# A change to a kernel

A Trainium2 kernel in Tile for eight cores. Each change is traced through the code before it is run; then its result is given, and at the end why.

## The inputs

From the reference program:

~~~python
kernel_name = 'mk_vit_tower_d1_tok_img768_r4_71fe2c'
~~~

The reference program's inputs, by name, type and shape, before any split over the cores:

~~~text
x: bfloat16 [16, 3, 128, 128]
L0_tok_patch_w: bfloat16 [192, 3, 16, 16]
L0_tok_patch_b: bfloat16 [192]
L0_tok_ln_g: bfloat16 [192]
L0_tok_ln_b: bfloat16 [192]
L0_tok_qkv_w: bfloat16 [192, 576]
L0_tok_qkv_b: bfloat16 [576]
L0_tok_proj_w: bfloat16 [192, 192]
L0_tok_proj_b: bfloat16 [192]
L0_tok_ff1_w: bfloat16 [192, 768]
L0_tok_ff1_b: bfloat16 [768]
L0_tok_ff2_w: bfloat16 [768, 192]
L0_tok_ff2_b: bfloat16 [192]
L0_attn_w_in: bfloat16 [576, 192]
L0_attn_w_out: bfloat16 [192, 192]
L0_ffn_w_fc: bfloat16 [768, 192]
L0_ffn_b_fc: bfloat16 [768]
L0_ffn_w_proj: bfloat16 [192, 768]
L0_ffn_b_proj: bfloat16 [192]
L0_ffn_alpha_e: bfloat16 [3]
L0_ffn_alpha_r: bfloat16 [3]
~~~

## The kernel

This version passes the check below.

~~~python
import numpy as np
from concourse import mybir
import concourse.bass as bass
F32 = mybir.dt.float32
BF = mybir.dt.bfloat16
F16 = mybir.dt.float16
I16 = mybir.dt.int16
ALU = mybir.AluOpType
ACT = mybir.ActivationFunctionType
AX = mybir.AxisListType
ET = mybir.EngineType
MAGIC = 12582912.0
O16 = 1536.0
D = 192
FF = 768
NLE = "natural_log_exp_and_others"
def input_shard_spec():
    return {"x": (("core_a", "core_b", "hbm"), None, None, None)}
def _tables():
    c = np.zeros((128, D + 6), np.float32)
    pos = np.arange(64, dtype=np.float32)[:, None]
    i = np.arange(D // 2, dtype=np.float32)[None, :]
    ang = pos / np.power(np.float32(10000.0), 2.0 * i / D)
    pe = np.zeros((64, D), np.float32)
    pe[:, 0::2] = np.sin(ang)
    pe[:, 1::2] = np.cos(ang)
    c[:64, :D] = pe
    c[64:, :D] = pe
    par = (np.arange(128) // 16) % 2
    o = D
    for q in range(2):
        m = (par == q).astype(np.float32)
        c[:, o + q] = m
        c[:, o + 2 + q] = -O16 * m
    c[:, o + 4] = 1e-5
    b = np.zeros((128, 32 + FF), np.float32)
    b[:64, 0:16] = 1.0
    b[64:, 16:32] = 1.0
    for j in range(3):
        for t in range(2):
            for p in range(2):
                u = 2 * j + t
                b[4 * j + 2 * t + p, 32 + u * 128 + p * 64 : 32 + u * 128 + p * 64 + 64] = -1.0
    m = np.zeros((64, D + FF), np.float32)
    h = np.arange(FF)
    e = np.arange(D)
    for base in (0, 32):
        for a, E in enumerate((96, 144, 192)):
            for k, R in enumerate((2, 3, 4)):
                r = base + a * 3 + k
                m[r, :D] = e < E
                m[r, D:] = h < R * E
    return c, b, m
def kernel(tc, ins, outs):
    nc = tc.nc
    with tc.manual_schedule(engines={ET.PE, ET.Activation, ET.DVE, ET.Pool}):
        _body(tc, nc, ins, outs[0])
def _body(tc, nc, ins, out):
    V, S, P, T, SY = nc.vector, nc.scalar, nc.gpsimd, nc.tensor, nc.sync
    cn, bn, mn = _tables()
    bfnp = mybir.dt.np(BF)
    itab = nc.inline_tensor(np.eye(128, dtype=np.float32).astype(bfnp), name="itab")
    ctab = nc.inline_tensor(cn, name="ctab")
    btab = nc.inline_tensor(bn.astype(bfnp), name="btab")
    mtab = nc.inline_tensor(mn.astype(bfnp), name="mtab")
    with (
        tc.sbuf_pool(name="w", bufs=1) as wp,
        tc.sbuf_pool(name="act", bufs=1) as ap,
        tc.psum_pool(name="psS", bufs=1) as psS,
        tc.psum_pool(name="psH", bufs=2) as psH,
        tc.psum_pool(name="psD", bufs=1) as psD,
        tc.psum_pool(name="psA", bufs=2) as psA,
    ):
        def sb(shape, dt, name):
            return ap.tile(list(shape), dt, name=name)
        def wt(shape, dt, name):
            return wp.tile(list(shape), dt, name=name)
        def pa(shape, dt=F32):
            return psA.tile(list(shape), dt, name="pa", tag="pa")
        def ph(shape=(128, 512), dt=F32):
            return psH.tile(list(shape), dt, name="hp", tag="hp")
        def pq(shape=(128, 3, 512), dt=F32):
            return psS.tile(list(shape), dt, name="sp", tag="sp")
        def ph2():
            ts = [ph(), ph()]
            return ts, (lambda u: ts[u // 3][:, (u % 3) * 128 : (u % 3) * 128 + 128])
        def flat(t_):
            return t_.rearrange("p a b -> p (a b)")
        def mm(o_, l, r, first, last=True):
            T.matmul(o_, lhsT=l, rhs=r, start=first, stop=last, skip_group_check=True)
        recvs = {}
        for k, n in (("c1", 4), ("c2", 1), ("c3", 1), ("c4", 2), ("c5", 2)):
            recvs[k] = sb([128, 32, n], F32, "recv_" + k)
        recv6 = sb([96, 8, 16], F32, "recv6")
        gath = sb([128, 2, 4, D], BF, "gath")
        idb = wt([128, 128], BF, "idb")
        S.dma_start(out=idb[:], in_=itab[:])
        S.preload_act_table_set(NLE)
        pw_nat = wt([96, 2, FF], BF, "pw_nat")
        pwin = ins["L0_tok_patch_w"].rearrange("(t p) c h w -> p t (c h w)", p=96)
        for t in range(2):
            SY.dma_start(out=pw_nat[:, t, :], in_=pwin[:, t, :])
        X = wt([96, 16, 128], BF, "X")
        xin = ins["x"].rearrange("b c (h p) w -> c p b h w", p=16)
        Xv = X[:].rearrange("(c p q) n w -> c p q n w", p=16, q=2)
        for k, (c, b, q) in enumerate([(c, b, q) for c in range(3) for b in range(2) for q in range(2)]):
            eng = P if k % 2 else (S if k in (0, 4) else SY)
            eng.dma_start(out=Xv[c, :, q, b * 8 : b * 8 + 8, 0:120], in_=xin[c, :, b, :, q * 8 : q * 8 + 120])
        rows = wt([1, 2048], BF, "rows")
        off = {}
        pos = 0
        def vec(pre, k):
            return ins["L0_" + pre + k][:].unsqueeze(0)
        def rowload(pre, k):
            nonlocal pos
            n = ins["L0_" + pre + k].shape[0]
            P.dma_start(out=rows[0:1, pos : pos + n], in_=vec(pre, k))
            off[k] = pos
            pos += n
        def row(k, a=0, n=None):
            return rows[0:1, off[k] + a : off[k] + a + n]
        def load(eng, src, shape, name, dt=BF):
            t_ = wt(shape, dt, name)
            eng.dma_start(out=t_[0 : src.shape[0]] if src.shape[0] != shape[0] else t_[:], in_=src)
            return t_
        def wsrc(key, pat, p):
            return ins[key].rearrange(pat, p=p)
        g_t = load(SY, ins["L0_tok_ln_g"][:].unsqueeze(0).to_broadcast([128, D]), [128, D], "g_t")
        lb_t = load(SY, ins["L0_tok_ln_b"][:].unsqueeze(0).to_broadcast([128, D]), [128, D], "lb_t")
        ct = load(SY, ctab[:], [128, cn.shape[1]], "ct", F32)
        ff1w = load(SY, wsrc("L0_tok_ff1_w", "(t p) f -> p t f", 96), [97, 2, FF], "ff1w")
        ff2w = load(SY, wsrc("L0_tok_ff2_w", "(t p) f -> p t f", 128), [128, 6, D], "ff2w")
        qkvw = load(SY, wsrc("L0_tok_qkv_w", "(t p) f -> p t f", 96), [97, 2, 3 * D], "qkvw")
        win = load(SY, wsrc("L0_attn_w_in", "(p t) f -> p t f", 96), [96, 6, D], "win")
        mt = load(SY, mtab[:], [64, mn.shape[1]], "mt")
        bt = load(SY, btab[:], [128, bn.shape[1]], "bt")
        wout = load(SY, wsrc("L0_attn_w_out", "(p t) f -> p t f", 96), [96, 2, D], "wout")
        projw = load(SY, wsrc("L0_tok_proj_w", "(t p) f -> p t f", 96), [97, 2, D], "projw")
        wfc = load(SY, wsrc("L0_ffn_w_fc", "(p t) f -> p t f", 128), [128, 6, D], "wfc")
        wpr = load(SY, wsrc("L0_ffn_w_proj", "(t p) f -> p t f", 96), [96, 2, FF], "wpr")
        rowload("tok_", "patch_b")
        P.dma_start(out=ff1w[96:97, 1, :], in_=vec("tok_", "ff1_b"))
        rowload("tok_", "ff2_b")
        P.dma_start(out=qkvw[96:97, 1, :], in_=vec("tok_", "qkv_b"))
        rowload("ffn_", "alpha_e")
        rowload("ffn_", "alpha_r")
        P.dma_start(out=projw[96:97, 1, :], in_=vec("tok_", "proj_b"))
        bfc = load(P, ins["L0_ffn_b_fc"].rearrange("(p t) -> p t", p=128), [128, 6], "bfc")
        rowload("ffn_", "b_proj")
        idf_t = wt([128, 128], F32, "idf")
        idf = idf_t[:]
        pe_t = ct[:, 0:D]
        o = D
        m01 = [ct[0:96, o + q : o + q + 1] for q in range(2)]
        mO = [ct[0:96, o + 2 + q : o + 3 + q] for q in range(2)]
        eps = ct[:, o + 4 : o + 5]
        oblk = bt[:, 0:32]
        dum = wt([128, 512], BF, "dum")
        V.memset(dum[:], 1.0)
        ones = wt([1, 128], BF, "ones")
        V.memset(ones[:], 1.0)
        vbd1 = sb([128, 2, D], BF, "vbd1")
        V.memset(vbd1[:], 0.0)
        vbd2 = sb([128, 2, D], BF, "vbd2")
        V.memset(vbd2[:], 0.0)
        cneg = wt([128, 128], F16, "cneg")
        V.memset(cneg[:], -O16)
        cneg_b = wt([128, 64], BF, "cneg_b")
        V.memset(cneg_b[:], -128.0)
        arow = wt([1, 64], F32, "arow")
        V.memset(arow[:], 0.0)
        one1 = wt([1, 1], F32, "one1")
        V.memset(one1[:], 1.0)
        ones64 = wt([64, 1], BF, "ones64")
        V.memset(ones64[:], 1.0)
        xt_tiles = {}
        for name in ("x0T", "yT", "c1T", "x1T", "zT", "z3T"):
            xt_tiles[name] = [sb([96, 128], BF, name + "0"), sb([97, 128], BF, name + "1")]
            if name != "zT":
                V.memset(xt_tiles[name][1][96:97, :], 1.0)
        nbig = wt([128, 1], F32, "nbig")
        V.memset(nbig[:], -1e30)
        mx = sb([128, 4], F32, "mx")
        V.memset(mx[:], 0.0)
        am4 = sb([128, 2], F32, "am4")
        V.memset(am4[:], 0.0)
        am5 = sb([128, 2], F32, "am5")
        V.memset(am5[:], 0.0)
        dps = psD.tile([128, 512], F32, name="dps")
        def warm(n, cols=512):
            for _ in range(n):
                T.matmul(dps[:, 0:cols], lhsT=dum[:, 0:128], rhs=dum[:, 0:cols], start=True, stop=True, skip_group_check=True)
        def copy_round(o_, src, scale, off_):
            S.activation(o_, src, ACT.Copy, bias=off_, scale=scale)
        def rstd_of(var, n, name):
            p = var.shape[0]
            ln_ = sb([p, n], F32, name + "_l")
            S.activation(ln_[:], var, ACT.Ln, bias=eps[0:p])
            rs = sb([p, n], F32, name + "_rs")
            S.activation(rs[:], ln_[:], ACT.Exp, scale=-0.5)
            return rs
        def ln_stats(src, name):
            st = sb([128, 6], F32, name + "_st")
            V.bn_stats(st[:], src)
            mv = sb([128, 2], F32, name + "_mv")
            V.bn_aggr(mv[:], st[:])
            return mv, rstd_of(mv[:, 1:2], 1, name)
        warm(6)
        pwT = wt([96, 8, D], BF, "pwT")
        pws = [wt([96, 8, 96], BF, f"pws{t}") for t in range(2)]
        pwv = pw_nat[:].rearrange("p t (m s) -> p t s m", s=8)
        V.tensor_copy(pws[0][:], pwv[:, 0])
        S.copy(pws[1][:], pwv[:, 1])
        xp = pq()[:, 0, 0:D]
        tps = [ph([96, 4, D], BF), ph([96, 2, D], BF), pa([96, 2, D], BF)]
        for s_ in range(8):
            tp, si = (tps[0], s_) if s_ < 4 else (tps[s_ // 2 - 1], s_ % 2)
            for t in range(2):
                T.transpose(tp[:, si, t * 96 : t * 96 + 96], pws[t][:, s_, :], idb[0:96, 0:96])
        V.tensor_copy(pwT[:, 0:4, :], tps[0][:])
        S.copy(pwT[:, 4:6, :], tps[1][:])
        V.tensor_copy(pwT[:, 6:8, :], tps[2][:])
        warm(2)
        for s_ in range(8):
            mm(xp, X[:, :, s_::16], pwT[:, s_, :], s_ == 0, False)
        mm(xp, ones[:], row("patch_b", 0, D), False)
        bpe = wt([128, D], F32, "bpe")
        V.tensor_tensor(bpe[:], lb_t[:], pe_t, ALU.add)
        mv, rs = ln_stats(xp, "ln1")
        S.preload_act_table(ACT.Gelu_apprx_tanh)
        xg = sb([128, D], F32, "xg")
        V.scalar_tensor_tensor(xg[:], xp, mv[:, 0:1], g_t[:], ALU.subtract, ALU.mult)
        x0b = sb([128, D], BF, "x0b")
        V.scalar_tensor_tensor(x0b[:], xg[:], rs[:], bpe[:], ALU.mult, ALU.add)
        def evac2(src, name, split=True):
            o_ = xt_tiles[name]
            V.tensor_copy(o_[0][:], src[0][:])
            (S.copy if split else V.tensor_copy)(o_[1][0:96, :], src[1][:])
            return o_
        def transpose_bf(src, name, split=True):
            tp = [pa([96, 128], BF) for t in range(2)]
            for t in range(2):
                T.transpose(tp[t][:], src[:, t * 96 : t * 96 + 96], idb[:])
            return evac2(tp, name, split)
        def ff_hidden(xT, w1, name):
            ts, at = ph2()
            hT = sb([128, 6, 128], BF, name)
            for f in range(6):
                fs = slice(f * 128, f * 128 + 128)
                for kk in range(2):
                    mm(at(f), w1[0 : 96 + kk, kk, fs], xT[kk][:], f % 3 == 0 and kk == 0, kk == 1)
            for i in range(2):
                S.activation(flat(hT[:, 3 * i : 3 * i + 3, :]), ts[i][:, 0:384], ACT.Gelu_apprx_tanh)
            return hT
        V.tensor_copy(idf, idb[:])
        warm(4)
        x0T = transpose_bf(x0b, "x0T", False)
        x0 = sb([128, D], F32, "x0")
        V.scalar_tensor_tensor(x0[:], xg[:], rs[:], bpe[:], ALU.mult, ALU.add)
        warm(1)
        h0 = ff_hidden(x0T, ff1w, "h0")
        warm(1)
        S.preload_act_table_set(NLE)
        cmx = ph
        def colmax(col, p, name):
            ps = cmx()[:, 0:128]
            T.transpose(ps[:, 0:p], col.to_broadcast([p, 128]), idf[0:p, 0:p])
            o_ = sb([128, 1], F32, name)
            jk = sb([128, p], F32, name + "_jk")
            V.tensor_scalar(jk[:], ps[:, 0:p], 1.0 / 127.0, 1e-8 / 127.0, ALU.mult, ALU.max, accum_out=o_[:])
            return o_
        ae = row("alpha_e", 0, 3).unsqueeze(2).to_broadcast([1, 3, 3])
        ar = row("alpha_r", 0, 3).unsqueeze(1).to_broadcast([1, 3, 3])
        wcol = [sb([96, 1], F32, f"wcol{i}") for i in range(2)]
        V.tensor_reduce(wcol[0][:], win[:], AX.XY, ALU.max, apply_absolute_value=True)
        for base in (0, 32):
            V.tensor_tensor(arow[:, base : base + 9].rearrange("p (a b) -> p a b", b=3), ae, ar, ALU.mult)
        yp = [pa([96, 128]) for t in range(2)]
        for t in range(2):
            mm(yp[t][:], row("ff2_b", t * 96, 96), ones[:], True, False)
        for f in range(6):
            for t in range(2):
                mm(yp[t][:], ff2w[:, f, t * 96 : t * 96 + 96], h0[:, f, :], False, f == 5)
        yT = evac2(yp, "yT")
        swi = colmax(wcol[0][:], 96, "swi")
        iwi = sb([128, 1], F32, "iwi")
        V.reciprocal(iwi[:], swi[:])
        wq = sb([96, 6, D], F16, "wq")
        P.tensor_scalar(wq[:], win[:], iwi[0:96], O16, ALU.mult, ALU.add)
        idh = wt([128, 128], F16, "idh")
        P.tensor_copy(idh[:], idb[:])
        sv = sb([128, 4], F32, "sv")
        V.memset(sv[:, 0:1], 1.0)
        V.tensor_copy(sv[:, 1:4], swi[:].to_broadcast([128, 3]))
        fl1 = sb([128, 4], F32, "fl1")
        V.reciprocal(fl1[:], sv[:])
        fk = sb([128, 1], F32, "fk")
        V.tensor_scalar(fk[:], fl1[:, 1:2], fl1[:, 2:3], 4e-8 / 127.0, ALU.mult, ALU.mult)
        V.tensor_scalar_mul(fl1[:], fl1[:], 1e-8 / 127.0)
        def headcols(w, t, par):
            return w[:, t, 2 * D : 3 * D].rearrange("p (h r d) -> p h r d", r=2, d=16)[:, :, par, :]
        def qkv_mms(xT, w, biased):
            qk = [ph([96, 2, 128]), ph([96, 2, 128])]
            vp = pa([128, 2, 96])
            kn = [96, 97 if biased else 96]
            for i in (1, 0):
                for t in range(2):
                    for kk in range(2):
                        mm(qk[i][:, t, :], w[0 : kn[kk], kk, i * D + t * 96 : i * D + t * 96 + 96], xT[kk][0 : kn[kk], :],
                           t == 0 and kk == 0, kk == 1)
            for par in range(2):
                for b in range(2):
                    for kk in range(2):
                        mm(vp[64 * par : 64 * par + 64, b, :], xT[kk][0 : kn[kk], b * 64 : b * 64 + 64],
                           headcols(w, kk, par)[0 : kn[kk]], b == 0 and kk == 0, kk == 1)
            return qk[0], qk[1], vp
        def scores(qT, kbd, init=None):
            sp = pq()
            for part in range(2):
                if part == 0 and init is None:
                    continue
                for j in range(3):
                    for t in range(2):
                        for b in range(2):
                            js = slice(32 * j, 32 * j + 32)
                            T.matmul(sp[64 * b : 64 * b + 64, j, t * 128 : t * 128 + 128],
                                     lhsT=init[js, 0:64] if part == 0 else qT[js, t, b * 64 : b * 64 + 64],
                                     rhs=kbd[js, t, b].rearrange("p r k -> p (r k)"),
                                     start=(t == 0 and (part == 0 or init is None)), stop=True, skip_group_check=True)
            return sp
        def av(cp, aT, vbd, first=True, last=True):
            for j in range(3):
                for t in range(2):
                    for b in range(2):
                        hp_ = 3 * t + j
                        T.matmul(cp[t][32 * j : 32 * j + 32, b * 64 : b * 64 + 64],
                                 lhsT=vbd[:, b, hp_ * 32 : hp_ * 32 + 32],
                                 rhs=aT(2 * j + t, b),
                                 start=(first and b == 0), stop=last, skip_group_check=True)
        def vview(t_, par):
            return t_[64 * par : 64 * par + 64].rearrange("p b (h r d) -> p b h r d", r=2, d=16)[:, :, :, par, :]
        qp, kp, vp = qkv_mms(yT, qkvw, True)
        acp = pa([64, 1])
        mm(acp[:], arow[:], one1[:], True)
        kb1 = sb([96, 2, 2, 2, 64], BF, "kb1")
        kb1v = kb1[:].rearrange("p t b r k -> p (t b) r k")
        kv4 = kp[:].rearrange("p t (b k) -> p (t b) k", b=2)
        qT1 = sb([96, 2, 128], BF, "qT1")
        S.copy(qT1[:], qp[:])
        for par in range(2):
            V.tensor_scalar(kb1v[:, :, par, :], kv4, m01[par], None, ALU.mult)
        for par in range(2):
            S.copy(vview(vbd1, par), vp[64 * par : 64 * par + 64].rearrange("p b (h d) -> p b h d", d=16))
        sp1 = scores(qT1, kb1)
        for j in range(3):
            for t in range(2):
                for b in range(2):
                    js = slice(32 * j, 32 * j + 32)
                    c0 = 256 + t * 128 + b * 64
                    mm(sp1[:, j, c0 : c0 + 64], kb1[js, t, b].rearrange("p r k -> p (r k)"), qT1[js, t, b * 64 : b * 64 + 64], False)
        acol = wt([64, 1], F32, "acol")
        V.tensor_copy(acol[:], acp[:])
        nm1 = sb([128, 12], BF, "nm1")
        for j in range(3):
            V.tensor_reduce(nm1[:, 4 * j : 4 * j + 4], sp1[:, j, 0:256].rearrange("p (u k) -> p u k", k=64), AX.X, ALU.max)
        wqT = wt([96, 2, 3 * D], BF, "wqT")
        def wq_half(kk):
            tp = ph([96, 6, 96], F16)
            for t in range(6):
                T.transpose(tp[:, t, :], wq[:, t, kk * 96 : kk * 96 + 96], idh[0:96, 0:96])
            copy_round(wqT[:, kk, :].rearrange("p (e t) -> p t e", t=6), tp[:], 1.0, -O16)
        wq_half(0)
        nmp = pa([12, 128], BF)
        T.transpose(nmp[:], nm1[:], idb[:])
        nmT = sb([12, 128], BF, "nmT")
        V.tensor_copy(nmT[:], nmp[:])
        warm(1)
        for u in range(6):
            j, t = u // 2, u % 2
            mm(sp1[:, j, 256 + t * 128 : 384 + t * 128], bt[0:12, 32 + u * 128 : 160 + u * 128], nmT[:], False)
        aT1 = sb([128, 6, 128], BF, "aT1")
        for i in range(3):
            S.activation(flat(aT1[:, 2 * i : 2 * i + 2, :]), sp1[:, i, 256:512], ACT.Exp, scale=0.25)
        ahi = wt([64, 1], BF, "ahi")
        V.tensor_copy(ahi[:], acol[:])
        V.tensor_reduce(wcol[1][:], wout[:], AX.XY, ALU.max, apply_absolute_value=True)
        V.tensor_tensor(acol[32:64], acol[32:64], ahi[32:64], ALU.subtract)
        mo = wt([64, FF], BF, "mo")
        V.tensor_scalar(mo[:], mt[:, D:], acol[:], None, ALU.mult)
        warm(1)
        dn1 = ph([96, 2, 128])
        for j in range(3):
            for t in range(2):
                mm(dn1[32 * j : 32 * j + 32, t, :], oblk, aT1[:, 2 * j + t, :], t == 0)
        cp1 = [pa([96, 128]) for t in range(2)]
        av(cp1, lambda u, b: aT1[:, u, b * 64 : b * 64 + 64], vbd1)
        rd1 = sb([96, 2, 128], F32, "rd1")
        S.activation(rd1[:], dn1[:], ACT.Ln)
        S.activation(rd1[:], rd1[:], ACT.Exp, scale=-1.0)
        S.preload_act_table(ACT.Gelu_apprx_tanh)
        w0m = wt([128, 6, D + 1], BF, "w0m")
        w1m = wt([96, 2, FF], BF, "w1m")
        mo6 = mo[:].rearrange("k (p t) -> k t p", t=6)
        def w0_mask(ps, g):
            for i in range(2):
                mm(ps[:, i * D : i * D + D], mo6[:, 2 * g + i, :], mt[:, 0:D], i == 0, True)
                mm(ps[:, 384 + i : 385 + i], mo6[:, 2 * g + i, :], ones64[:], False, True)
        def w0_mul(ps, g):
            gs = slice(2 * g, 2 * g + 2)
            V.tensor_tensor(w0m[:, gs, 0:D], wfc[:, gs, :], ps[:, 0:384].rearrange("p (a b) -> p a b", a=2), ALU.mult)
            V.tensor_tensor(w0m[:, gs, D], bfc[:, gs], ps[:, 384:386], ALU.mult)
        def w1_mask(ps, t, hh):
            mm(ps[0:96, 0:384], mt[:, t * 96 : t * 96 + 96], mo[:, hh * 384 : hh * 384 + 384], True)
        def w1_mul(ps, t, hh):
            hs = slice(hh * 384, hh * 384 + 384)
            V.tensor_tensor(w1m[:, t, hs], wpr[:, t, hs], ps[0:96, 0:384], ALU.mult)
        w0T = wt([97, 2, FF], BF, "w0T")
        def w0_T(tp, t):
            n = 96 + t
            for f in range(6):
                T.transpose(tp[0:n, f, :], w0m[:, f, t * 96 : t * 96 + n], idb[:])
            S.copy(w0T[0:n, t, :].rearrange("p (e t) -> p t e", t=6), tp[0:n])
        w1T = wt([128, 6, D], BF, "w1T")
        def w1_T(tp, g):
            for f3 in range(3):
                f = g * 3 + f3
                for t in range(2):
                    T.transpose(tp[:, f3, t * 96 : t * 96 + 96], w1m[:, t, f * 128 : f * 128 + 128], idb[0:96, 0:96])
            S.copy(w1T[:, g * 3 : g * 3 + 3, :], tp[:])
        ps3 = pq()
        for g in range(3):
            w0_mask(ps3[:, g], g)
        c1T = xt_tiles["c1T"]
        for t in range(2):
            V.tensor_tensor(c1T[t][0:96, :], cp1[t][:], rd1[:, t, :], ALU.mult)
        xt_ = [pa([96, 128]) for t in range(2)]
        for t in range(2):
            mm(xt_[t][:], idb[0:96, 0:96], x0T[t][0:96, :], True, False)
            for kk in range(2):
                mm(xt_[t][:], projw[0 : 96 + kk, kk, t * 96 : t * 96 + 96], c1T[kk][:], False, kk == 1)
        x1T = evac2(xt_, "x1T", split=False)
        warm(1)
        h1 = ff_hidden(x1T, ff1w, "h1")
        S.preload_act_table_set(NLE)
        x1p = pa([128, D])
        for kk in range(2):
            mm(x1p[:], c1T[kk][:], projw[0 : 96 + kk, kk, :], kk == 0, kk == 1)
        x1 = sb([128, D], F32, "x1")
        V.tensor_tensor(x1[:], x1p[:], x0[:], ALU.add)
        for g in range(3):
            w0_mul(ps3[:, g], g)
        x2p = pa([128, D])
        mm(x2p[:], ones[:], row("ff2_b", 0, D), True, False)
        for f in range(6):
            mm(x2p[:], h1[:, f, :], ff2w[:, f, :], False, f == 5)
        wq_half(1)
        x2 = sb([128, D], F32, "x2")
        V.tensor_tensor(x2[:], x2p[:], x1[:], ALU.add)
        swo = colmax(wcol[1][:], 96, "swo")
        b1s = wt([1, D], BF, "b1s")
        bufs = [r[:] for r in recvs.values()] + [recv6[:], gath[:]]
        with tc.collective(replica_groups=[list(range(8))], shared_outs=bufs, sems=8) as cc:
            sems = list(cc.sems)
            def quad(cols, dst):
                n = dst.shape[1]
                V.tensor_reduce(dst, cols.unsqueeze(2).to_broadcast([128, n, 32]), AX.X, ALU.max, apply_transpose=True)
            def send(q, key):
                rv, n = recvs[key], q.shape[1]
                sem = sems.pop(0)
                src = q[0::32].unsqueeze(1).to_broadcast([4, 128, n])
                inc = cc.remote_dma_broadcast_einops(rv[:].rearrange("p (r a) n -> p r a n", a=4), src,
                                                     remote_sem=sem, repeat="R a p n -> S p R a n")
                g_ = sb([128, n if key == "c1" else 1], F32, key + "_g")
                waited = []
                def recv(floor, cols=(0,)):
                    if not waited:
                        cc.wait_inc(sem, inc, acquire=[rv[:]])
                    waited.append(1)
                    for i in cols:
                        src = rv[:, :, i] if key == "c1" else rv[:].rearrange("p x n -> p (x n)")
                        jk = sb([128, src.shape[1]], F32, f"{key}_jk{i}")
                        V.tensor_scalar(jk[:], src, 1.0 / 127.0, floor[:, i : i + 1], ALU.mult, ALU.max, accum_out=g_[:, i : i + 1])
                    return g_
                return recv
            def inv(g_, key):
                iv = sb([128, g_.shape[1]], F32, key + "_iv")
                V.reciprocal(iv[:], g_[:])
                return g_, iv
            def i16(t_):
                v = t_.bitcast(I16)
                if len(v.shape) == 2:
                    return v.rearrange("p (d z) -> p d z", z=2)[:, :, 0]
                return v.rearrange("p n (d z) -> p n d z", z=2)[:, :, :, 0]
            mv2, rs2 = ln_stats(x2[:], "ln2")
            ps3 = pq()
            w1_mask(ps3[:, 0], 0, 0)
            w1_mask(ps3[:, 1], 1, 0)
            w1_mul(ps3[:, 0], 0, 0)
            warm(3)
            zb = sb([128, D], BF, "zb")
            V.tensor_scalar(zb[:], x2[:], mv2[:, 0:1], rs2[:], ALU.subtract, ALU.mult)
            zT = transpose_bf(zb, "zT")
            warm(1)
            z = sb([128, D], F32, "z")
            V.tensor_scalar(z[:], x2[:], mv2[:, 0:1], rs2[:], ALU.subtract, ALU.mult)
            V.tensor_reduce(mx[:, 0:1], z[:], AX.X, ALU.max, apply_absolute_value=True)
            qp, kp, vp = qkv_mms(zT, wqT, False)
            V.tensor_reduce(mx[0:96, 2:3], kp[:], AX.XY, ALU.max, apply_absolute_value=True)
            V.tensor_reduce(mx[0:96, 1:2], qp[:], AX.XY, ALU.max, apply_absolute_value=True)
            V.tensor_reduce(mx[:, 3:4], vp[:], AX.XY, ALU.max, apply_absolute_value=True)
            q1 = sb([128, 4], F32, "q1")
            quad(mx[:], q1[:])
            rcv = send(q1[:], "c1")
            iwo = sb([128, 1], F32, "iwo")
            V.reciprocal(iwo[:], swo[:])
            w1_mul(ps3[:, 1], 1, 0)
            wo = sb([96, 2, D], F16, "wo")
            copy_round(wo[:], wout[:], iwo[0:96], O16)
            woT = wt([96, 2, D], F16, "woT")
            tp = pa([96, 2, 2, 96], F16)
            for kk in range(2):
                for t in range(2):
                    T.transpose(tp[:, kk, t, :], wo[:, t, kk * 96 : kk * 96 + 96], idh[0:96, 0:96])
            copy_round(woT[:].rearrange("p k (e t) -> p k t e", t=2), tp[:], 1.0, -O16)
            warm(6)
            g1 = rcv(fl1, (1, 2))
            i1 = sb([128, 4], F32, "i1")
            V.reciprocal(i1[:, 1:3], g1[:, 1:3])
            tq = sb([96, 2, 128], F16, "tq")
            copy_round(tq[:], qp[:], i1[0:96, 1:2], O16)
            tk = sb([96, 2, 128], F16, "tk")
            V.tensor_scalar(tk[:], kp[:], i1[0:96, 2:3], O16, ALU.mult, ALU.add)
            kb2 = sb([96, 2, 2, 2, 64], F16, "kb2")
            kb2v = kb2[:].rearrange("p t b r k -> p (t b) r k")
            tkv = tk[:].rearrange("p t (b k) -> p (t b) k", b=2)
            for par in range(2):
                V.tensor_scalar(kb2v[:, :, par, :], tkv, -O16, m01[par], ALU.add, ALU.mult)
            warm(2)
            sp2 = scores(tq, kb2, init=cneg)
            rcv(fl1, (3, 0))
            i1b = sb([128, 4], F32, "i1b")
            V.reciprocal(i1b[:], g1[:])
            s4p = g1
            tv = sb([128, 2, 96], F16, "tv")
            copy_round(tv[:], vp[:], i1b[:, 3:4], O16)
            am = sb([128, 1], F32, "am")
            V.tensor_reduce(am[:], sp2[:, :, 0:256], AX.XY, ALU.max, apply_absolute_value=True)
            q2 = sb([128, 1], F32, "q2")
            quad(am[:], q2[:])
            rcv = send(q2[:], "c2")
            s4 = sb([128, 4], F32, "s4")
            V.tensor_tensor(s4[:], s4p[:], sv[:], ALU.mult)
            sqk = sb([128, 1], F32, "sqk")
            V.tensor_scalar(sqk[:], s4[:, 1:2], s4[:, 2:3], 0.25, ALU.mult, ALU.mult)
            fl2 = sb([128, 1], F32, "fl2")
            V.tensor_scalar(fl2[:], i1b[:, 1:2], i1b[:, 2:3], fk[:], ALU.mult, ALU.mult)
            fv = sb([128, 1], F32, "fv")
            V.tensor_scalar(fv[:], i1b[:, 3:4], fl1[:, 3:4], None, ALU.mult)
            for par in range(2):
                copy_round(vview(vbd2, par), tv[64 * par : 64 * par + 64].rearrange("p b (h d) -> p b h d", d=16), 1.0, -O16)
            w0_T(ph([97, 6, 128], BF), 0)
            warm(3)
            w0_T(ph([97, 6, 128], BF), 1)
            warm(4)
            nm2 = sb([128, 12], F32, "nm2")
            V.tensor_reduce(nm2[:].rearrange("p (j u) -> p j u", u=4), sp2[:, :, 0:256].rearrange("p j (u k) -> p j u k", k=64), AX.X, ALU.max, negate=True)
            g2, i2 = inv(rcv(fl2), "c2")
            cm = sb([128, 12], F32, "cm")
            V.tensor_scalar(cm[:], nm2[:], i2[:], MAGIC, ALU.mult, ALU.add)
            se = sb([128, 1], F32, "se")
            t2 = sb([128, 12, 64], F32, "t2")
            e2 = sb([128, 12, 64], F32, "e2")
            s2 = sb([128, 12], F32, "s2")
            for j in range(3):
                js = slice(4 * j, 4 * j + 4)
                V.scalar_tensor_tensor(t2[:, js, :], sp2[:, j, 0:256].rearrange("p (u k) -> p u k", k=64), i2[:],
                                       cm[:, js].unsqueeze(2).to_broadcast([128, 4, 64]), ALU.mult, ALU.add)
                if j == 0:
                    V.tensor_tensor(se[:], g2[:], sqk[:], ALU.mult)
                S.activation(e2[:, js, :], i16(t2[:, js, :]), ACT.Exp, scale=se[:])
            for j in range(3):
                js = slice(4 * j, 4 * j + 4)
                V.reduce_sum(s2[:, js], e2[:, js, :], axis=AX.X)
            am3 = sb([128, 1], F32, "am3")
            V.tensor_reduce(am3[:], s2[:], AX.X, ALU.min, negate=True)
            q3 = sb([128, 1], F32, "q3")
            quad(am3[:], q3[:])
            rcv = send(q3[:], "c3")
            r2 = sb([128, 12], F32, "r2")
            V.reciprocal(r2[:], s2[:])
            p2 = [sb([128, 4, 64], F16, f"p2{j}") for j in range(3)]
            warm(4)
            ps3 = pq()
            for t in range(2):
                w1_mask(ps3[:, t], t, 1)
            mm(ps3[0:1, 2, 0:D], mo[:, 0:1], mt[:, 0:D], True)
            cp2 = [pa([96, 128]) for t in range(2)]
            av(cp2, lambda u, b: cneg_b[:, 0:64], vbd2, True, False)
            pTs = [ph([128, 512], F16), ph([128, 512], F16)]
            pT = lambda u: pTs[u // 3][:, (u % 3) * 128 : (u % 3) * 128 + 128]
            for j in (2, 0, 1):
                js = slice(4 * j, 4 * j + 4)
                (P if j == 2 else V).tensor_tensor(p2[j][:], e2[:, js, :], r2[:, js].unsqueeze(2).to_broadcast([128, 4, 64]), ALU.mult)
            for j in range(3):
                for t in range(2):
                    T.transpose(pT(2 * j + t), flat(p2[j][:, 2 * t : 2 * t + 2, :]), idh[:])
            warm(1)
            g3 = rcv(nbig)
            i3 = sb([128, 1], F32, "i3")
            V.tensor_scalar_mul(i3[:], g3[:], -127.0 * 127.0)
            aT2 = [sb([128, 3, 128], BF, f"aT2{i}") for i in range(2)]
            copy_round(flat(aT2[0][:]), pTs[0][:, 0:384], i3[:], 128.0)
            V.tensor_scalar(flat(aT2[1][:]), pTs[1][:, 0:384], i3[:], 128.0, ALU.mult, ALU.add)
            av(cp2, lambda u, b: aT2[u // 3][:, u % 3, b * 64 : b * 64 + 64], vbd2, False, True)
            for t in range(2):
                V.tensor_reduce(am4[0:96, t : t + 1], cp2[t][:], AX.X, ALU.max, apply_absolute_value=True)
            q4 = sb([128, 2], F32, "q4")
            quad(am4[:], q4[:])
            rcv = send(q4[:], "c4")
            sa = sb([128, 1], F32, "sa")
            V.reciprocal(sa[:], i3[:])
            sav = sb([128, 1], F32, "sav")
            V.tensor_tensor(sav[:], sa[:], s4[:, 3:4], ALU.mult)
            fl4 = sb([128, 1], F32, "fl4")
            V.tensor_tensor(fl4[:], fv[:], i3[:], ALU.mult)
            yq = [ph([96, 128]) for t in range(2)]
            for t in range(2):
                for kk in range(2):
                    mm(yq[t][:], woT[:, kk, t * 96 : t * 96 + 96], cneg[0:96, :], kk == 0, False)
            warm(3)
            zh = sb([128, D], F16, "zh")
            V.tensor_scalar(zh[:], z[:], i1b[:, 0:1], O16, ALU.mult, ALU.add)
            g4, i4 = inv(rcv(fl4), "c4")
            cq = [sb([96, 128], F16, f"cq{t}") for t in range(2)]
            V.tensor_scalar(cq[0][:], cp2[0][:], i4[0:96], O16, ALU.mult, ALU.add)
            copy_round(cq[1][:], cp2[1][:], i4[0:96], O16)
            for kk in range(2):
                for t in range(2):
                    mm(yq[t][:], woT[:, kk, t * 96 : t * 96 + 96], cq[kk][:], False, kk == 1)
            scw = sb([128, 1], F32, "scw")
            V.scalar_tensor_tensor(scw[:], g4[:], sav[:], swo[:], ALU.mult, ALU.mult)
            fl5 = sb([128, 1], F32, "fl5")
            V.tensor_scalar(fl5[:], i4[:], fl4[:], iwo[:], ALU.mult, ALU.mult)
            for t in range(2):
                V.tensor_reduce(am5[0:96, t : t + 1], yq[t][:], AX.X, ALU.max, apply_absolute_value=True)
            q5 = sb([128, 2], F32, "q5")
            quad(am5[:], q5[:])
            rcv = send(q5[:], "c5")
            zs = sb([96, 2, 128], F32, "zs")
            ztp = pa([96, 2, 128], F16)
            for t in range(2):
                T.transpose(ztp[:, t, :], zh[:, t * 96 : t * 96 + 96], idh[:])
            w1_T(pa([128, 3, D], BF), 0)
            warm(4)
            V.tensor_scalar(zs[:], ztp[:], -O16, s4[0:96, 0:1], ALU.add, ALU.mult)
            w1_mul(ps3[:, 0], 0, 1)
            g5, i5 = inv(rcv(fl5), "c5")
            ty = [sb([96, 128], F32, f"ty{t}") for t in range(2)]
            sy = sb([128, 1], F32, "sy")
            V.tensor_tensor(sy[:], g5[:], scw[:], ALU.mult)
            V.tensor_scalar(ty[0][:], yq[0][:], i5[0:96], MAGIC, ALU.mult, ALU.add)
            copy_round(ty[1][:], yq[1][:], i5[0:96], MAGIC)
            r = sb([96, 2, 128], F32, "r")
            st6 = sb([96, 2, 8], F32, "st6")
            for t in range(2):
                V.scalar_tensor_tensor(r[:, t], i16(ty[t][:]), sy[0:96], zs[:, t], ALU.mult, ALU.add)
            for t in range(2):
                V.bn_stats(st6[:, t, 0:6], r[:, t, :])
            V.tensor_reduce(st6[:, :, 6], r[:], AX.X, ALU.max)
            V.tensor_reduce(st6[:, :, 7], r[:], AX.X, ALU.min, negate=True)
            sem = sems.pop(0)
            inc = cc.remote_dma_broadcast_einops(recv6[:], st6[:].rearrange("p t s -> p (t s)"), remote_sem=sem, repeat="R p f -> S p R f")
            w1_mul(ps3[:, 1], 1, 1)
            warm(4)
            cc.wait_inc(sem, inc, acquire=[recv6[:]])
            rv6 = recv6[:].rearrange("p r (t s) -> p r t s", s=8)
            mv6 = sb([96, 2, 2], F32, "mv6")
            for t in range(2):
                V.bn_aggr(mv6[:, t, :], rv6[:, :, t, 0:6])
            rs6 = rstd_of(mv6[:, :, 1], 2, "rs6")
            ext = sb([96, 2, 2], F32, "ext")
            V.tensor_reduce(ext[:], rv6[:, :, :, 6:8].rearrange("p r t s -> p t s r"), AX.X, ALU.max)
            dv = sb([96, 2, 2], F32, "dv")
            V.tensor_tensor(dv[:, :, 0], ext[:, :, 0], mv6[:, :, 0], ALU.subtract)
            V.tensor_tensor(dv[:, :, 1], ext[:, :, 1], mv6[:, :, 0], ALU.add)
            dd = sb([96, 2], F32, "dd")
            V.tensor_reduce(dd[:], dv[:], AX.X, ALU.max)
            dm = sb([96, 2], F32, "dm")
            V.tensor_tensor(dm[:], dd[:], rs6[:], ALU.mult)
            dx = sb([96, 1], F32, "dx")
            V.tensor_reduce(dx[:], dm[:], AX.X, ALU.max)
            rn = [sb([96, 128], F32, f"rn{t}") for t in range(2)]
            for t in range(2):
                (P if t else V).tensor_scalar(rn[t][:], r[:, t], mv6[:, t, 0:1], rs6[:, t : t + 1], ALU.subtract, ALU.mult)
            s6 = colmax(dx[:], 96, "s6")
            i6 = sb([128, 1], F32, "i6")
            V.reciprocal(i6[:], s6[:])
            q6 = sb([96, 2, 128], F16, "q6")
            for t in range(2):
                V.tensor_scalar(q6[:, t], rn[t][:], i6[0:96], O16, ALU.mult, ALU.add)
            so6 = sb([128, 1], F32, "so6")
            S.mul(so6[:], s6[:], -O16)
            x2o = sb([128, D], F32, "x2o")
            S.activation(x2o[:], x2[:], ACT.Identity, bias=so6[:])
            warm(2)
            qtp = pa([128, D], F16)
            for t in range(2):
                T.transpose(qtp[:, t * 96 : t * 96 + 96], q6[:, t, :], idh[0:96, 0:96])
            x3 = sb([128, D], F32, "x3")
            V.scalar_tensor_tensor(x3[:], qtp[:], s6[:], x2o[:], ALU.mult, ALU.add)
            w1_T(pa([128, 3, D], BF), 1)
            mv3, rs3 = ln_stats(x3[:], "ln3")
            S.preload_act_table(ACT.Gelu_apprx_tanh)
            z3 = sb([128, D], BF, "z3")
            V.tensor_tensor(b1s[:], ps3[0:1, 2, 0:D], row("b_proj", 0, D), ALU.mult)
            V.tensor_scalar(z3[:], x3[:], mv3[:, 0:1], rs3[:], ALU.subtract, ALU.mult)
            warm(4)
            z3T = transpose_bf(z3, "z3T", False)
            warm(1)
            h3 = ff_hidden(z3T, w0T, "h3")
            op = pa([128, D])
            mm(op[:], ones[:], b1s[:], True, False)
            for f in range(6):
                mm(op[:], h3[:, f, :], w1T[:, f, :], False, f == 5)
            ob = sb([128, D], BF, "ob")
            V.tensor_tensor(ob[:], op[:], x3[:], ALU.add)
            for b in range(2):
                sem = sems.pop(0)
                inc = cc.remote_dma_broadcast_einops(gath[:, b], ob[64 * b : 64 * b + 64, :], remote_sem=sem,
                                                     repeat="R (i j) f -> S (R i) j f", sizes={"j": 4})
                cc.wait_inc(sem, inc, acquire=[gath[:, b]])
        ov = out.rearrange("b s d -> (b s) d").rearrange("(r b i j) d -> r i b (j d)", r=8, b=2, j=4)
        for b in range(2):
            (SY if b else S).dma_start(out=ov[:, :, b], in_=gath[:, b].rearrange("p j d -> p (j d)"))
~~~

## The check

Each version is built for the chip and then run in the instruction-level simulator with its race detector on. The run must end, and the outputs must be finite and agree with the reference within bounds. A version can fail by a data race, a semaphore race, a deadlock, NaN or inf, wrong values, a read of memory that it has not written, or a refusal by the build. The simulator fills memory that was never written with NaN and refuses most reads of bytes that still belong to an earlier tile. Tile gives a tile its slot at its first write; tiles of one tag take their slots in the order in which the code first writes them, while other ready work may be reordered; a deadlock over slots is found when the kernel is built. The race detector takes semaphore waits and drains, with what follows from them, as order. Queue order serves between TensorE's matmuls and transposes, except in the row-tile case below; on another engine it does not order a compute instruction's write after an earlier compute instruction's read, whatever the distance. It also counts as data races, when nothing orders them, two engines on one PSUM bank and 32-partition quadrant, reads included; two matmuls from different row tiles of one tiling mode into one bank and quadrant; and two Pool instructions in which different Q7 cores both read or both write the same 16 partitions, the cores being counted from each operand's start partition. A wait on an engine's compute instruction covers its earlier compute instructions. Most reads of SBUF or PSUM bytes last written under another tensor's name are refused, padding included.

## Change 1, to the kernel above

~~~diff
--- before.py
+++ after.py
@@ -59,7 +59,6 @@
     V, S, P, T, SY = nc.vector, nc.scalar, nc.gpsimd, nc.tensor, nc.sync
     cn, bn, mn = _tables()
     bfnp = mybir.dt.np(BF)
-    itab = nc.inline_tensor(np.eye(128, dtype=np.float32).astype(bfnp), name="itab")
     ctab = nc.inline_tensor(cn, name="ctab")
     btab = nc.inline_tensor(bn.astype(bfnp), name="btab")
     mtab = nc.inline_tensor(mn.astype(bfnp), name="mtab")
@@ -93,19 +92,20 @@
             recvs[k] = sb([128, 32, n], F32, "recv_" + k)
         recv6 = sb([96, 8, 16], F32, "recv6")
         gath = sb([128, 2, 4, D], BF, "gath")
+        X = wt([96, 8, 128], BF, "X")
+        P.dma_start(out=X[:], in_=ins["x"].rearrange("b c (g r) w -> (b c g) r w", r=8))
         idb = wt([128, 128], BF, "idb")
-        S.dma_start(out=idb[:], in_=itab[:])
         S.preload_act_table_set(NLE)
-        pw_nat = wt([96, 2, FF], BF, "pw_nat")
-        pwin = ins["L0_tok_patch_w"].rearrange("(t p) c h w -> p t (c h w)", p=96)
+        pwn = [wt([96, FF], BF, f"pwn{t}") for t in range(2)]
         for t in range(2):
-            SY.dma_start(out=pw_nat[:, t, :], in_=pwin[:, t, :])
-        X = wt([96, 16, 128], BF, "X")
-        xin = ins["x"].rearrange("b c (h p) w -> c p b h w", p=16)
-        Xv = X[:].rearrange("(c p q) n w -> c p q n w", p=16, q=2)
-        for k, (c, b, q) in enumerate([(c, b, q) for c in range(3) for b in range(2) for q in range(2)]):
-            eng = P if k % 2 else (S if k in (0, 4) else SY)
-            eng.dma_start(out=Xv[c, :, q, b * 8 : b * 8 + 8, 0:120], in_=xin[c, :, b, :, q * 8 : q * 8 + 120])
+            (S if t else SY).dma_start(out=pwn[t][:], in_=ins["L0_tok_patch_w"][t * 96 : t * 96 + 96].rearrange("p c h w -> p (c h w)"))
+        S.preload_act_table_set(NLE)
+        P.memset(idb[:], 1.0)
+        P.affine_select(idb[:], idb[:], [[-1, 128]], ALU.is_equal, 0.0, base=0, channel_multiplier=1)
+        prm = wt([96, 96], BF, "prm")
+        for b in range(2):
+            P.tensor_copy(prm[:].rearrange("p (c u b h) -> p b c u h", c=3, u=2, b=2)[:, b],
+                          idb[0:96, 48 * b : 48 * b + 48].rearrange("p (c h u) -> p c u h", c=3, u=2))
         rows = wt([1, 2048], BF, "rows")
         off = {}
         pos = 0
@@ -205,24 +205,31 @@
             mv = sb([128, 2], F32, name + "_mv")
             V.bn_aggr(mv[:], st[:])
             return mv, rstd_of(mv[:, 1:2], 1, name)
-        warm(6)
-        pwT = wt([96, 8, D], BF, "pwT")
-        pws = [wt([96, 8, 96], BF, f"pws{t}") for t in range(2)]
-        pwv = pw_nat[:].rearrange("p t (m s) -> p t s m", s=8)
-        V.tensor_copy(pws[0][:], pwv[:, 0])
-        S.copy(pws[1][:], pwv[:, 1])
+        warm(3)
+        pwT = [wt([128, 6, 96], BF, f"pwT{t}") for t in range(2)]
+        XT = wt([128, 96, 8], BF, "XT")
         xp = pq()[:, 0, 0:D]
-        tps = [ph([96, 4, D], BF), ph([96, 2, D], BF), pa([96, 2, D], BF)]
-        for s_ in range(8):
-            tp, si = (tps[0], s_) if s_ < 4 else (tps[s_ // 2 - 1], s_ % 2)
-            for t in range(2):
-                T.transpose(tp[:, si, t * 96 : t * 96 + 96], pws[t][:, s_, :], idb[0:96, 0:96])
-        V.tensor_copy(pwT[:, 0:4, :], tps[0][:])
-        S.copy(pwT[:, 4:6, :], tps[1][:])
-        V.tensor_copy(pwT[:, 6:8, :], tps[2][:])
-        warm(2)
-        for s_ in range(8):
-            mm(xp, X[:, :, s_::16], pwT[:, s_, :], s_ == 0, False)
+        def pw_T(t):
+            tp = pa([128, 6, 96], BF)
+            for k in range(6):
+                T.transpose(tp[:, k, :], pwn[t][:, k * 128 : k * 128 + 128], idb[0:96, 0:96])
+            S.copy(pwT[t][:], tp[:])
+        Xw = X[:].rearrange("p r (w q) -> p w r q", q=16)
+        Xp = []
+        for i, (w0, nw, f) in enumerate(((0, 4, V.tensor_copy), (4, 2, S.copy), (6, 2, V.tensor_copy))):
+            t_ = wt([96, nw, 8, 16], BF, f"Xp{i}")
+            f(t_[:], Xw[:, w0 : w0 + nw])
+            Xp += [t_[:, k].rearrange("p r q -> p (r q)") for k in range(nw)]
+        pw_T(0)
+        for i in range(2):
+            tp = ph([128, 4, 96])
+            for w in range(4):
+                mm(tp[:, w, :], Xp[4 * i + w], prm[:], w == 0)
+            V.tensor_copy(XT[:, :, 4 * i : 4 * i + 4], tp[:].rearrange("p w n -> p n w"))
+        pw_T(1)
+        for t in range(2):
+            for k in range(6):
+                mm(xp[:, t * 96 : t * 96 + 96], XT[:, 16 * k : 16 * k + 16].rearrange("p n w -> p (n w)"), pwT[t][:, k, :], t == 0 and k == 0, False)
         mm(xp, ones[:], row("patch_b", 0, D), False)
         bpe = wt([128, D], F32, "bpe")
         V.tensor_tensor(bpe[:], lb_t[:], pe_t, ALU.add)
~~~

### Trace

1. Hunks in order.
 - Hunk 1 removes `itab`.
 - Hunk 2 makes `X` `[96, 8, 128]`, loaded by one Pool DMA. It splits the patch weights into `pwn[0]` and `pwn[1]` on SY and S, repeats the NLE preload, builds `idb` on Pool with memset and `affine_select`, and adds `prm` `[96, 96]`.
 - Hunk 3 shortens the warm-up and replaces `pws`/`pwT` by `pwT[t]` `[128, 6, 96]`, `XT` `[128, 96, 8]` and `Xp0..2`. It uses tag "pa" twice (BF, 1152 bytes), tag "hp" twice (F32, 1536 bytes) and the "sp" slot for `xp`, and rewrites the patch matmuls.

2. Removed names. `itab` was read only by the removed `S.dma_start(out=idb[:], in_=itab[:])`. `pw_nat`, `pwin`, `Xv`, `pws`, `pwv` and `tps` have no later reader in the printed code. Nothing dangles.

3. The `X` load. The old loop took b = 0..1, c = 0..2, 8 patch rows of 16, and columns up to 8+120 = 128, so x is `[2, 3, 128, 128]` per core. With r=8, g has 16 values and (b c g) is 2·3·16 = 96. The strides are 49152, 16384 and 1024 elements. 16·1024 = 16384 and 3·16384 = 49152, so the group merges into one step of 1024. Each partition receives 8·128 contiguous elements, and every byte of `X` is written. Does the DMA cast? The old code loaded the same input into a BF tile from S and SY, and the Trainium skill's DMA page ties casts to GpSimd. The input is therefore already BF, and a Pool queue would be legal either way.

4. The `pwn` loads. `[t * 96 : t * 96 + 96]` with "p c h w -> p (c h w)" gives `[96, 768]`, matching the tile. The dtype is the one that SY loaded before.

5. `idb`. Memset writes 1.0 to all 128x128. `affine_select` with pattern `[[-1, 128]]`, base 0 and multiplier 1 evaluates p - j. It keeps the 1.0 where that is 0 and fills 0.0 elsewhere, which is the identity. Could different Q7 cores meet on the same partitions? Both operands start at partition 0 and span 128, so core k stays on 16k..16k+15. The write after write and the in-place read are dependencies that the framework records on `idb`. The exact argument order of `affine_select` is not printed; out, input, pattern, compare, fill is the natural reading, and the Trainium skill does not say.

6. `prm`. Destination column c·32 + u·16 + b·8 + h takes source column 48b + 16c + 2h + u.
 - For b=0, c=0, u=0, h=0..7: columns 0..7 take 0, 2, ..., 14.
 - For b=1, c=2, u=1, h=7: column 64+16+8+7 = 95 takes 48+32+14+1 = 95.
 - The two copies cover 48 columns each, all 96 in total, and write disjoint columns. Each operand has three free dimensions and starts at partition 0. SBUF only, so Pool is allowed.

7. `Xp`. `Xw` is p, w, r, q with w=8. The three copies take windows 0..3, 4..5 and 6..7, giving lists of 4, 2 and 2 entries. `Xp[w]` is `[96, 128]`, contiguous, with column r·16+q. The tiles are separate and each is fully written, two by V and one by S.

8. `pw_T(0)`. The transpose input is `[96, 128]`, the identity is `idb[0:96, 0:96]` and the output is `[128, 96]` BF at byte 192k. The PSUM page warns that 2-byte transposes write aligned pairs; 96 is even and 192k is a multiple of 4, so each element lands at its own address. The tile needs 6·192 = 1152 bytes, one bank. `S.copy` then fills all of `pwT[0]`. `pw_T(1)` does the same in the other "pa" slot.

9. The permutation matmuls. In `mm(tp[:, w, :], Xp[4 * i + w], prm[:], w == 0)`, K=96, M=128 and N=96. Column n receives `X` partition prm(n), partition r·16+q. Do the later w lose or add stale data? w=0 has start and clears the bits of the bank. w=1, 2, 3 find clear bits in their own columns and overwrite. The PSUM page describes exactly this idiom for disjoint columns. The last byte is 4·96·4 = 1536, inside the bank. One nonzero per column means the sum is exact, and rounding to BF in `XT` changes nothing.

10. The `XT` copies. The source "p w n -> p n w" is `[128, 96, 4]`; the destination `XT[:, :, 4i : 4i+4]` has the same shape. i=0 writes w 0..3 and i=1 writes w 4..7, so all 768 elements are filled before the `xp` matmuls.

11. The patch product. `XT[:, 16k : 16k+16]` flattens to 128 columns, (b·8+h)·8 + w = b·64 + h·8 + w, the token order that the positional table and the output use. k = 2c+u. Row r·16+q of `pwT[t][:, k]` is weight k·128 + r·16 + q = c·256 + (8u+r)·16 + q, matching image row 8u+r of the patch.
 - k=0: c=0, u=0.
 - k=3: c=1, u=1, n = 48..63, as in `prm` (32+16).
 - k=5: n = 80..95.
 Contraction agrees throughout.

12. Accumulation in `xp`. Start is set only at t=0, k=0. At t=1, k=0, columns 96..191 have clear bits and are overwritten; k=1..5 add. The bias matmul with K=1 then adds on all 192 columns. K=128 and K=1 both begin at row 0, so no two row tiles of one mode meet in the bank.

13. Slots and waits. Is there a cycle? S runs the Xp1 copy, then pwT[0], then pwT[1]. V runs Xp0, Xp2, XT half 0, XT half 1. PE runs `pw_T(0)`, four matmuls, four matmuls, `pw_T(1)`, then `xp`. S's Xp1 copy waits only for the `X` DMA; `pw_T(0)` waits only for Pool and pwn[0]. Two "pa" and two "hp" first writes fit two slots each. The next ones (`transpose_bf`, `ff_hidden`) follow the copies that free them. Pool's chain needs nothing from PE, so no loop closes.

14. PSUM neighbours. S reads one "pa" bank while PE writes "hp" or the other "pa" bank; V reads "hp" banks. Same-bank pairs are ordered by the tile dependency from matmul to copy.

15. Space and tables. Old per-partition bytes: 3072+4096+3072+3072 = 13312. New: 3072+2048+2304+192+1536+2048 = 11200. It shrinks. The second `preload_act_table_set(NLE)` reloads the same set, and the ScalarE page puts copy in every set.

16. Weighing. No fault was met. The riskiest new access is the read of `XT` in token order through `prm`; the line `prm[:].rearrange("p (c u b h) -> p b c u h", ...)[:, b]` closes it, since its column order is the one that `16 * k` slices. What remains is the unprinted signature of `affine_select`. The forecast is a pass.

Verdict before the run: it passes the check (chance of passing: 87 in 100).

### Result

The version passed the check.

## Why change 1 passed

A near version read memory that it had not written, or went out of bounds:

~~~text
concourse.bass_interp.WorkerFailure: Worker process crashed during simulation: 1 (exit code 1), 2 (exit code 1), 3 (exit code 1), 5 (exit code 1), 6 (exit code 1), 7 (exit code 1)
Worker 1 raised ValueError: X_121: access pattern [[32768, 3], [1, 16384]] at element offset 0, with 2-byte elements, spans bytes [0, 32768) of each partition, counted from the tensor's first byte there, but the tensor's bytes there are [0, 2048). On trn2 a run past the end does not wrap into the next partition: it lands on whatever is allocated after the tensor in the same one. Keep the access inside the tensor, or allocate one tensor that covers the whole range
[cut]
~~~

From that version to this one (the hunks that bear on the fault; one other is left out):

~~~diff
--- before.py
+++ after.py
@@ -94,7 +94,5 @@
         gath = sb([128, 2, 4, D], BF, "gath")
         X = wt([96, 8, 128], BF, "X")
-        Xb = X[:].rearrange("(c b g) r w -> b c g (r w)", c=3, b=2)
-        for b in range(2):
-            (SY if b else P).dma_start(out=Xb[b], in_=ins["x"][b].rearrange("c (g r) w -> c g (r w)", r=8))
+        P.dma_start(out=X[:], in_=ins["x"].rearrange("b c (g r) w -> (b c g) r w", r=8))
         idb = wt([128, 128], BF, "idb")
         S.preload_act_table_set(NLE)
@@ -105,4 +103,8 @@
         P.memset(idb[:], 1.0)
         P.affine_select(idb[:], idb[:], [[-1, 128]], ALU.is_equal, 0.0, base=0, channel_multiplier=1)
+        prm = wt([96, 96], BF, "prm")
+        for b in range(2):
+            P.tensor_copy(prm[:].rearrange("p (c u b h) -> p b c u h", c=3, u=2, b=2)[:, b],
+                          idb[0:96, 48 * b : 48 * b + 48].rearrange("p (c h u) -> p c u h", c=3, u=2))
         rows = wt([1, 2048], BF, "rows")
         off = {}
@@ -221,12 +223,12 @@
         pw_T(0)
         for i in range(2):
-            tp = ph([128, 4, 96], BF)
+            tp = ph([128, 4, 96])
             for w in range(4):
-                T.transpose(tp[:, w, :], Xp[4 * i + w], idb[0:96, 0:96])
-            V.tensor_copy(XT[:, :, :, :, 4 * i : 4 * i + 4], tp[:].rearrange("p w (c h u) -> p c u h w", c=3, u=2))
+                mm(tp[:, w, :], Xp[4 * i + w], prm[:], w == 0)
+            V.tensor_copy(XT[:, :, 4 * i : 4 * i + 4], tp[:].rearrange("p w n -> p n w"))
         pw_T(1)
         for t in range(2):
             for k in range(6):
-                mm(xp[:, t * 96 : t * 96 + 96], XT[:, k // 2, k % 2].rearrange("p h w -> p (h w)"), pwT[t][:, k, :], t == 0 and k == 0, False)
+                mm(xp[:, t * 96 : t * 96 + 96], XT[:, 16 * k : 16 * k + 16].rearrange("p n w -> p (n w)"), pwT[t][:, k, :], t == 0 and k == 0, False)
         mm(xp, ones[:], row("patch_b", 0, D), False)
         bpe = wt([128, D], F32, "bpe")
~~~

It could most easily have broken at the load of `X`. `P.dma_start(out=X[:], in_=ins["x"].rearrange("b c (g r) w -> (b c g) r w", r=8))` keeps the partition as dim 0 of the SBUF side and does the blocking on the DRAM side.

The near version used `X[:].rearrange("(c b g) r w -> b c g (r w)", c=3, b=2)` and took `Xb[b]`. There c became dim 0, with step 32 rows of 1024 elements = 32768. The 16 g rows merged with the data into `[1, 16384]`. That is the message's `[[32768, 3], [1, 16384]]`: 16384 two-byte elements are 32768 bytes, in a partition where `X` has 2048. The message states the rule, and the SBUF and DMA pages agree: later dims run on inside the partition.

The legal load leaves partitions in (b c g) order, so b is no longer next to h. `prm` restores the order: its column c·32 + u·16 + b·8 + h holds its one at row 48b + 16c + 2h + u. The slice `XT[:, 16 * k : 16 * k + 16]` is then channel c and half u for k = 2c + u. `mm(tp[:, w, :], Xp[4 * i + w], prm[:], w == 0)` writes disjoint columns after one clear, so nothing is added to stale data.

On a chip. No chip run of this version is shown, and a pass in the simulator leaves that open.

The trace in hindsight. The forecast was right. 

Step 3 decided the load: 16·1024 = 16384 and 3·16384 = 49152, so each partition receives its own 1024 elements. It did not state that an SBUF operand's partitions come from dim 0 alone, which is the rule the near version broke. Steps 6 and 11 closed the order that the load forces, and step 9 the accumulation bits.

Step 5 rested on a guess, the argument order of `affine_select`; the passing run settles that doubt for the simulator. The byte sums in step 15, 13312 and 11200, recount correctly.

To carry over. When a change reshapes a DMA load, check that the SBUF side steps partitions only in dim 0. If the blocking moves to the DRAM side, follow the new partition order through the permutation to the slice that consumes it.
